# A change to a kernel

A Trainium2 kernel in Tile for eight cores. Each change is traced through the code before it is run; then its result is given, and at the end why.

## The inputs

From the reference program:

~~~python
kernel_name = 'mk_conv_seq_d1_conv_nchw64_c0af1e'
_drawn_inputs = setup_float32
def setup_float32(seed: int = 0):
    np.random.seed(seed)
    _w = jnp.asarray
    def _rec_inputs():
        import jax
        import jax.numpy as jnp
        _gk = jax.random.key(0)
        x = -0.000125 + 0.9999 * jax.random.normal(jax.random.fold_in(_gk, 1), (2, 64, 512, 512), jnp.float32)
        return x
    x = _rec_inputs()
    def _L0_conv_setup():
        import jax, jax.numpy as jnp
        import numpy as np
        from jax import lax
        _REC_LO = np.array([0.23037781330885523, 0.7148465705525415, 0.6308807679295904, -0.02798376941698385, -0.18703481171888114, 0.030841381835986965, 0.032883011666982945, -0.010597401784997278], dtype=np.float32)
        _DEC_LO = _REC_LO[::-1].copy()
        _DEC_HI = (_REC_LO * np.array([-1.0, 1.0] * 4, dtype=np.float32)).copy()
        _FLEN = 8
        _K = 0.1
        _LN_EPS = 1e-05
        def _dwt_last(x):
            pad = [(0, 0)] * (x.ndim - 1) + [(_FLEN - 1, _FLEN - 1)]
            xe = jnp.pad(x, pad, mode='symmetric')[..., 1:]
            L = xe.shape[-1]
            lhs = xe.reshape(-1, 1, L)
            rhs = jnp.stack([jnp.asarray(_DEC_LO[::-1]), jnp.asarray(_DEC_HI[::-1])])[:, None, :]
            y = lax.conv_general_dilated(lhs, rhs, window_strides=(2,), padding='VALID')
            y = y.reshape(x.shape[:-1] + (2, y.shape[-1]))
            return (y[..., 0, :], y[..., 1, :])
        def _dwt_axis(x, axis):
            x = jnp.swapaxes(x, axis, -1)
            a, d = _dwt_last(x)
            return (jnp.swapaxes(a, axis, -1), jnp.swapaxes(d, axis, -1))
        key = jax.random.key(0)
        k1, k2, k3 = jax.random.split(key, 3)
        B, C, H, W = (2, 64, 512, 512)
        x = jax.random.normal(k1, (B, C, H, W), dtype=jnp.float32)
        conv_w = jax.random.normal(k2, (C, C), dtype=jnp.float32) * (1.0 / np.sqrt(C))
        conv_b = jax.random.normal(k3, (C,), dtype=jnp.float32) * 0.01
        ln_w = jnp.ones((C,), dtype=jnp.float32)
        ln_b = jnp.zeros((C,), dtype=jnp.float32)
        return {'x': x, 'conv_w': conv_w, 'conv_b': conv_b, 'ln_w': ln_w, 'ln_b': ln_b}
    _L0_conv_all = _L0_conv_setup()
    _L0_conv_in = {k: v for k, v in _L0_conv_all.items() if k in ('conv_w', 'conv_b', 'ln_w', 'ln_b', )}
    del _L0_conv_all
    return {
        "x": x,
        "L0_conv_conv_w": _L0_conv_in["conv_w"],
        "L0_conv_conv_b": _L0_conv_in["conv_b"],
        "L0_conv_ln_w": _L0_conv_in["ln_w"],
        "L0_conv_ln_b": _L0_conv_in["ln_b"],
    }
def setup_float32(seed=0):
    import zlib
    import numpy as np
    out = dict(_drawn_inputs(seed))
    spreads = {'L0_conv_ln_w': (1.0, 0.2), 'L0_conv_ln_b': (0.0, 0.1)}
    factors = {'L0_conv_conv_b': 5.937}
    for name, (base, spread) in spreads.items():
        noise = np.random.default_rng([zlib.crc32(name.encode()), seed]).standard_normal(out[name].shape)
        drawn = base * np.exp(spread * noise) if base else spread * noise
        out[name] = jnp.asarray(drawn.astype(out[name].dtype))
    for name, factor in factors.items():
        out[name] = (out[name] * factor).astype(out[name].dtype)
    return out
def setup_inputs():
    return {k: jnp.asarray(v).astype(jnp.bfloat16) for k, v in setup_float32(0).items()}
~~~

## The kernel

This version passes the check below.

~~~python
import numpy as np
import ml_dtypes
from concourse import mybir, bass
from concourse.libnrt import get_dma_mask_from_physical, logical_to_physical_core_id, PhysicalAddress
BF = mybir.dt.bfloat16
F32 = mybir.dt.float32
A = mybir.AluOpType
AF = mybir.ActivationFunctionType
NPBF = ml_dtypes.bfloat16
NU = 9
NR = 2 * NU
SETS = 2
ORD = [1, 4, 2, 6, 5, 3, 7]
NW = 259
REC_LO = np.array([0.23037781330885523, 0.7148465705525415, 0.6308807679295904, -0.02798376941698385,
                   -0.18703481171888114, 0.030841381835986965, 0.032883011666982945, -0.010597401784997278], np.float32)
DEC_HI = REC_LO * np.array([-1.0, 1.0] * 4, np.float32)
FLO = REC_LO
FHI = DEC_HI[::-1].copy()
def input_shard_spec():
    return {}
def _dwt_matrix(filt):
    m = np.zeros((512, NW), np.float32)
    for i in range(NW):
        for t in range(8):
            r = 2 * i - 6 + t
            if r < 0:
                r = -1 - r
            if r > 511:
                r = 1023 - r
            m[r, i] += filt[t]
    return m
def _resize_matrix():
    m = np.zeros((NW, 512), np.float32)
    for h in range(512):
        y = (h + 0.5) * NW / 512 - 0.5
        f = int(np.floor(y))
        t = y - f
        m[min(max(f, 0), NW - 1), h] += 1 - t
        m[min(max(f + 1, 0), NW - 1), h] += t
    return m
PERM = [1, 0] + list(range(2, NU))
COMBO = [(0, 0), (0, 1)] + [(1, j) for j in range(4)] + [(2, j) for j in range(2, 6)] + [(3, j) for j in range(4, 8)] + [(4, 6), (4, 7)]
def _unit_tables(n):
    lo, hi, res = _dwt_matrix(FLO), _dwt_matrix(FHI), _resize_matrix()
    r0 = 16 * (n % 32)
    xs = min(max(r0 - 8, 0), 480)
    hs = int(np.floor((r0 + 0.5) * NW / 512 - 0.5))
    ma = np.zeros((4, 32, 4, 2, 10), np.float32)
    for q in range(10):
        i = hs + q
        if not 0 <= i < NW:
            continue
        for f, m in enumerate((lo, hi)):
            col = m[:, i]
            assert np.abs(col[xs:xs + 32]).sum() >= np.abs(col).sum() * 0.9999
            for cc in range(4):
                ma[cc, :, cc, f, q] = col[xs:xs + 32]
    co = np.zeros((64, 2, 16, 2), np.float32)
    tot = np.zeros(16)
    for ci, (p, j) in enumerate(COMBO):
        for hh in range(2):
            i = hs + 2 * p + hh
            if not 0 <= i < NW:
                continue
            for h in range(2):
                co[:, hh, ci, h] = res[i, r0 + 2 * j + h]
                tot[2 * j + h] += res[i, r0 + 2 * j + h]
    assert np.allclose(tot, 1.0, atol=1e-5)
    return ma.reshape(128, 80), co.reshape(128, 32), (n // 32, xs, r0)
def _tables():
    tma = np.zeros((8, 128, NU, 80), np.float32)
    tco = np.zeros((8, 128, NU, 32), np.float32)
    tof = np.zeros((8, NU * 3), np.int32)
    cache = {}
    for pid in range(8):
        for u in range(NU):
            n = 63 if pid == 0 else (pid - 1) * NU + PERM[u]
            if n not in cache:
                cache[n] = _unit_tables(n)
            ma, co, of = cache[n]
            tma[pid, :, u] = ma
            tco[pid, :, u] = co
            tof[pid, 3 * u:3 * u + 3] = of
    return tma.reshape(8, 128, NU * 80), tco.reshape(8, 128, NU * 32), tof
def _band_w():
    lo, hi = _dwt_matrix(FLO), _dwt_matrix(FHI)
    wb = np.zeros((128, 2, 4, 2, 67), np.float32)
    for k in range(4):
        for w in range(128):
            l = lo[128 * k + w, 64 * k:64 * k + 67]
            g = hi[128 * k + w, 64 * k:64 * k + 67]
            wb[w, 0, k, 0], wb[w, 0, k, 1] = g, -g
            wb[w, 1, k, 0], wb[w, 1, k, 1] = l, l
    return wb
CH = [(0, 128), (128, 128), (256, 3)]
def _band_r():
    res = _resize_matrix()
    rw = np.zeros((128, 3, 512), np.float32)
    rng = []
    for a, (s, n) in enumerate(CH):
        rw[:n, a] = res[s:s + n]
        nz = np.nonzero(np.abs(res[s:s + n]).sum(0))[0]
        rng.append((int(nz[0]), int(nz[-1]) + 1))
    return rw, rng
def kernel(tc, ins, outs):
    nc = tc.nc
    out = outs[0]
    x = ins["x"]
    pid = nc.partition_id()
    g = nc.gpsimd
    tma, tco, tof = _tables()
    rw, rng = _band_r()
    d_ma = nc.inline_tensor(tma.astype(NPBF), name="d_ma")
    d_co = nc.inline_tensor(tco.astype(NPBF), name="d_co")
    d_of = nc.inline_tensor(tof, name="d_of")
    d_wb = nc.inline_tensor(_band_w().reshape(128, -1).astype(NPBF), name="d_wb")
    d_rw = nc.inline_tensor(rw.reshape(128, -1).astype(NPBF), name="d_rw")
    selv = np.zeros((2, 64, 8, 8, 2), np.float32)
    for j in range(8):
        for h in range(2):
            selv[h, :, j, j, h] = 1.0 / 64
    d_sv = nc.inline_tensor(selv.reshape(128, 128).astype(NPBF), name="d_sv")
    lo2, hi2 = rng[2]
    NX = hi2 - lo2
    r3 = np.broadcast_to(rw[0:3, 2, lo2:hi2].T[None], (128, NX, 3)).reshape(128, NX * 3)
    d_r3 = nc.inline_tensor(np.ascontiguousarray(r3).astype(NPBF), name="d_r3")
    rsd = nc.dram_tensor("rsd", [NU, 8, 2, 512], BF, kind="Internal")
    cen = np.eye(64, dtype=np.float32) - 1.0 / 64
    d_ce = nc.inline_tensor(np.concatenate([cen, cen], 1).astype(NPBF), name="d_ce")
    arr = [[tc.alloc_semaphore(f"arr{s}_{r}") for r in range(1, 8)] for s in range(SETS)]
    credit = [[tc.alloc_semaphore(f"cr{s}_{r}") for r in range(1, 8)] for s in range(SETS)]
    got = [tc.alloc_semaphore(f"got{s}") for s in range(SETS)]
    NST = 4
    sent = [tc.alloc_semaphore(f"sent{j}") for j in range(NST)]
    from contextlib import ExitStack
    with ExitStack() as es:
        pool = es.enter_context(tc.sbuf_pool(name="sbuf", bufs=1))
        pxw = es.enter_context(tc.sbuf_pool(name="pxw", bufs=6))
        pxm = es.enter_context(tc.sbuf_pool(name="pxm", bufs=4))
        p2 = es.enter_context(tc.sbuf_pool(name="p2", bufs=2))
        p1 = es.enter_context(tc.sbuf_pool(name="p1", bufs=1))
        py = es.enter_context(tc.sbuf_pool(name="py", bufs=4))
        psa = es.enter_context(tc.psum_pool(name="psa", bufs=4))
        psb = es.enter_context(tc.psum_pool(name="psb", bufs=3))
        psv = es.enter_context(tc.psum_pool(name="psv", bufs=1))
        recv = [[pool.tile([128, 4, 512], BF, name=f"recv{s}_{r}") for r in range(1, 8)] for s in range(SETS)]
        stg = [pool.tile([128, 4, 512], BF, name=f"stg{j}") for j in range(NST)]
        ma = pool.tile([128, NU, 80], BF, name="ma")
        co = pool.tile([128, NU, 32], BF, name="co")
        of = pool.tile([1, NU * 3], mybir.dt.int32, name="of")
        wb = pool.tile([128, 2, 4, 2, 67], BF, name="wb")
        rwt = pool.tile([128, 2, 512], BF, name="rwt")
        sv = pool.tile([128, 8, 16], BF, name="sv")
        rt3 = pool.tile([128, NX, 3], BF, name="rt3")
        lnwh = pool.tile([128, 1], BF, name="lnwh")
        lnw = pool.tile([128, 1], F32, name="lnw")
        ce = pool.tile([64, 128], BF, name="ce")
        w64 = pool.tile([64, 64], BF, name="w64")
        wd1 = pool.tile([64, 64, 2], BF, name="wd1")
        wd2 = pool.tile([64, 2, 64], BF, name="wd2")
        cb = pool.tile([64, 1], BF, name="cb")
        w2 = pool.tile([128, 64], BF, name="w2")
        bd = pool.tile([128, 128], BF, name="bd")
        bc = pool.tile([128, 1], F32, name="bc")
        lnbh = pool.tile([128, 1], BF, name="lnbh")
        lnb = pool.tile([128, 1], F32, name="lnb")
        one = pool.tile([128, 1], F32, name="one")
        epst = pool.tile([128, 1], F32, name="epst")
        def setup_dma():
            q = nc.scalar
            q.dma_start(out=wb[:], in_=d_wb[:, :])
            q.dma_start(out=w64[:], in_=ins["L0_conv_conv_w"][:, :])
            q.dma_start(out=ce[:], in_=d_ce[:, :])
            q.dma_start(out=cb[:], in_=ins["L0_conv_conv_b"].rearrange("(c a) -> c a", a=1))
            q.dma_start(out=co[:], in_=d_co[bass.ds(pid, 1), :, :].rearrange("a p f -> (a p) f"))
            q.dma_start(out=rt3[:], in_=d_r3[:, :])
            q.dma_start(out=rwt[:], in_=d_rw[:, 0:1024])
            q.dma_start(out=sv[:], in_=d_sv[:, :])
            for h in range(2):
                q.dma_start(out=lnbh[64 * h:64 * h + 64], in_=ins["L0_conv_ln_b"].rearrange("(c a) -> c a", a=1))
                q.dma_start(out=lnwh[64 * h:64 * h + 64], in_=ins["L0_conv_ln_w"].rearrange("(c a) -> c a", a=1))
        def setup():
            nc.vector.memset(one[:], 1.0 + 1e-6)
            nc.vector.memset(epst[:], 1e-5)
            nc.vector.memset(bd[:], 0.0)
            for h in range(2):
                nc.vector.tensor_copy(wd1[:, :, h], w64[:])
                nc.vector.tensor_copy(wd2[:, h, :], w64[:])
            pw = psa.tile([128, 512], F32, name="pw", tag="a")
            nc.tensor.matmul(pw[:, 0:64], lhsT=wd1[:], rhs=ce[:, 0:64], start=True, stop=True)
            nc.vector.tensor_copy(w2[:], pw[:, 0:64])
            pw2 = psa.tile([128, 512], F32, name="pw2", tag="a")
            nc.tensor.matmul(pw2[:, 0:64], lhsT=wd2[:], rhs=ce[:, 0:64], start=True, stop=True)
            nc.vector.tensor_copy(bd[0:64, 0:64], pw2[0:64, 0:64])
            nc.vector.tensor_copy(bd[64:128, 64:128], pw2[64:128, 0:64])
            pw3 = psa.tile([128, 512], F32, name="pw3", tag="a")
            nc.tensor.matmul(pw3[:, 0:1], lhsT=ce[:], rhs=cb[:], start=True, stop=True)
            nc.vector.tensor_copy(bc[:], pw3[:, 0:1])
        def setup_late():
            nc.vector.tensor_copy(lnb[:], lnbh[:])
            nc.vector.tensor_copy(lnw[:], lnwh[:])
        def load(b, xs, r0, qs=(None,)):
            qs = [q or nc.sync for q in qs]
            xw = []
            for t in range(4):
                tl = pxw.tile([128, 4, 512], BF, name="xw")
                src = x.rearrange("b (t g cc) h w -> b t cc h g w", t=4, cc=4)[bass.ds(b, 1), t, :, bass.ds(xs, 32), :, :]
                for cc in range(4):
                    qs[cc % len(qs)].dma_start(out=tl[32 * cc:32 * cc + 32], in_=src[0, cc])
                xw.append(tl)
            xm = []
            for hf in range(2):
                tl = pxm.tile([128, 4, 512], BF, name="xm")
                src = x[bass.ds(b, 1), :, bass.ds(r0 + 8 * hf, 8), :].rearrange("b c (j two) w -> b two c j w", two=2)
                for h in range(2):
                    nc.sync.dma_start(out=tl[64 * h:64 * h + 64], in_=src[0, h])
                xm.append(tl)
            return xw, xm
        def build_g(u):
            G = p2.tile([128, 32, 64], BF, name="G")
            g.tensor_tensor(out=G[:], in0=w2[:, None, :].broadcast_to([128, 32, 64]),
                            in1=co[:, u, :, None].broadcast_to([128, 32, 64]), op=A.mult)
            return G
        class Unit:
            def __init__(self, u, xw, xm, G, emit):
                self.u, self.xw, self.xm, self.G, self.emit = u, xw, xm, G, emit
            def front(self):
                u, xw = self.u, self.xw
                P = p2.tile([128, 4, 10, 64, 2], BF, name="P")
                ei = 0
                for k in range(4):
                    for g0, gn in ((0, 6), (6, 5), (11, 5)):
                        pa = psa.tile([128, 512], F32, name="pa", tag="a")
                        for gi in range(gn):
                            gg = g0 + gi
                            nc.tensor.matmul(pa[:, 80 * gi:80 * gi + 80], lhsT=xw[gg // 4][:, gg % 4, 128 * k:128 * k + 128],
                                             rhs=ma[:, u, :], start=True, stop=True)
                        o = P[:, k, :, 4 * g0:4 * (g0 + gn), :].rearrange("w f c h -> w c f h")
                        i = pa[:, 0:80 * gn].rearrange("w (c f h) -> w c f h", f=10, h=2)
                        if ei % 2 == 0:
                            nc.scalar.activation(o, i, AF.Copy)
                        else:
                            nc.vector.tensor_copy(o, i)
                        ei += 1
                        yield
                s = p2.tile([128, 5, 256], BF, name="s")
                sR = p2.tile([128, 5, NX], BF, name="sR")
                self.s, self.sR = s, sR
                pe = psa.tile([128, 512], F32, name="pe", tag="a")
                pev = pe[:, 0:30].rearrange("m (p s w) -> m p s w", p=5, s=2)
                self.pev = pev
                R50 = float(np.sqrt(50.0))
                pus = []
                for p in range(5):
                    pu = psa.tile([128, 512], F32, name="pu", tag="a")
                    puv = pu[:].rearrange("m (s w) -> m s w", s=2)
                    pus.append(puv)
                    for k in range(4):
                        cols = 67 if k < 3 else 64
                        for f in range(2):
                            lhs = P[:, k, 5 * f + p]
                            if k > 0 and f == 0:
                                nc.tensor.matmul(puv[:, :, 64 * k:64 * k + 3], lhsT=lhs, rhs=wb[:, f, k, :, 0:3], start=False, stop=False)
                                nc.tensor.matmul(puv[:, :, 64 * k + 3:64 * k + cols], lhsT=lhs, rhs=wb[:, f, k, :, 3:cols], start=False, stop=False)
                            else:
                                nc.tensor.matmul(puv[:, :, 64 * k:64 * k + cols], lhsT=lhs, rhs=wb[:, f, k, :, 0:cols],
                                                 start=(k == 0 and f == 0), stop=(k == 3 and f == 1))
                            if k == 3:
                                nc.tensor.matmul(pev[:, p], lhsT=lhs, rhs=wb[:, f, k, :, 64:67], start=(f == 0), stop=(f == 1))
                    if p < 4:
                        if p % 2 == 0:
                            sq = p1.tile([128, 2, 2, 256], BF, name="sq")
                            q = p2.tile([128, 512], BF, name="q")
                            ln = p1.tile([128, 512], F32, name="ln")
                        h = p % 2
                        nc.scalar.activation(sq[:, h], puv, AF.Square, scale=R50)
                        if p == 2:
                            yield
                            nc.vector.tensor_tensor(out=s[:, 0], in0=pus[0][:, 0, :], in1=qp[:, 0:256], op=A.mult)
                            nc.vector.tensor_tensor(out=s[:, 1], in0=pus[1][:, 0, :], in1=qp[:, 256:512], op=A.mult)
                        yield
                        nc.vector.tensor_tensor(out=q[:, 256 * h:256 * h + 256], in0=sq[:, h, 0], in1=sq[:, h, 1], op=A.add)
                        if h == 1:
                            yield
                            nc.scalar.activation(ln[:], q[:], AF.Ln, bias=one[:])
                            yield
                            nc.scalar.activation(q[:], ln[:], AF.Exp, scale=-1.0)
                            qp = q
                            yield
                    else:
                        sq4 = p1.tile([128, 2, 272], BF, name="sq4")
                        q4 = p1.tile([128, 272], BF, name="q4")
                        ln4 = p1.tile([128, 272], F32, name="ln4")
                        self.q4, self.ln4, self.pu4 = q4, ln4, puv
                        nc.scalar.activation(sq4[:, :, 0:256], puv, AF.Square, scale=R50)
                        nc.scalar.activation(sq4[:, :, 256:271].rearrange("m s (p w) -> m p s w", w=3), pev, AF.Square, scale=R50)
                        yield
                        nc.vector.tensor_tensor(out=s[:, 2], in0=pus[2][:, 0, :], in1=qp[:, 0:256], op=A.mult)
                        nc.vector.tensor_tensor(out=s[:, 3], in0=pus[3][:, 0, :], in1=qp[:, 256:512], op=A.mult)
                        nc.vector.tensor_tensor(out=q4[:, 0:271], in0=sq4[:, 0, 0:271], in1=sq4[:, 1, 0:271], op=A.add)
                        yield
            def ext1(self):
                nc.scalar.activation(self.ln4[:, 0:271], self.q4[:, 0:271], AF.Ln, bias=one[:])
            def ext2(self):
                nc.scalar.activation(self.q4[:, 0:271], self.ln4[:, 0:271], AF.Exp, scale=-1.0)
            def ext3(self):
                nc.vector.tensor_tensor(out=self.s[:, 4], in0=self.pu4[:, 0, :], in1=self.q4[:, 0:256], op=A.mult)
                qe = p1.tile([128, 5, 3], F32, name="qe")
                self.qe = qe
                nc.vector.tensor_tensor(out=qe[:], in0=self.pev[:, :, 0, :],
                                        in1=self.q4[:, 256:271].rearrange("m (p w) -> m p w", w=3), op=A.mult)
            def ext4(self):
                me = p1.tile([128, 5, NX, 3], F32, name="me")
                self.me = me
                nc.vector.tensor_tensor(out=me[:], in0=self.qe[:, :, None, :].broadcast_to([128, 5, NX, 3]),
                                        in1=rt3[:, None, :, :].broadcast_to([128, 5, NX, 3]), op=A.mult)
            def ext5(self):
                with nc.allow_low_precision(reason="bf16 matmul operand"):
                    nc.vector.tensor_reduce(out=self.sR[:], in_=self.me[:], op=A.add, axis=mybir.AxisListType.X)
            def back(self):
                u, s, sR, G, xm = self.u, self.s, self.sR, self.G, self.xm
                T = p2.tile([128, 2, 1024], BF, name="T")
                exts = [self.ext1, self.ext2, self.ext3, self.ext4, self.ext5]
                for hf in range(2):
                    if hf == 1:
                        while len(exts) > 2:
                            exts.pop(0)()
                    for a, (c0, cn) in enumerate(CH[:2]):
                        pt = psb.tile([128, 512], F32, name="pt", tag="b")
                        for idx, (p, lo_, ln_, dst) in enumerate(
                                ((1, 2, 4, 0), (0, 0, 2, 0), (2, 6, 2, 2)) if hf == 0 else ((3, 10, 4, 0), (2, 8, 2, 0), (4, 14, 2, 2))):
                            nc.tensor.matmul(pt[:, 128 * dst:128 * (dst + ln_)], lhsT=s[:, p, c0:c0 + cn],
                                             rhs=G[:, 2 * lo_:2 * (lo_ + ln_), :], start=(idx == 0), stop=(idx == 2))
                        if a == 0:
                            nc.scalar.activation(T[:, a, 512 * hf:512 * hf + 512], pt[:], AF.Copy)
                        else:
                            nc.vector.tensor_copy(T[:, a, 512 * hf:512 * hf + 512], pt[:])
                        if exts:
                            exts.pop(0)()
                        yield
                while exts:
                    exts.pop(0)()
                pv = psv.tile([128, 512], F32, name="pv", tag="v")
                self.ys = []
                pend = []
                def flush(keep):
                    while len(pend) > keep:
                        kind, j, y, y2 = pend.pop(0)
                        jj = j % 4
                        if kind == 0:
                            nc.vector.tensor_tensor(out=y2[:, jj - 1:jj + 1], in0=y[:, jj - 1:jj + 1], in1=y[:, jj - 1:jj + 1], op=A.mult)
                        else:
                            nc.tensor.matmul(pv[0:16, :], lhsT=sv[:, j, :], rhs=y2[:, jj, :], start=(j == 0), stop=(j == 7))
                for hf in range(2):
                    y = py.tile([128, 4, 512], BF, name="y")
                    self.ys.append(y)
                    y2 = p2.tile([128, 4, 512], BF, name="y2")
                    for jj in range(4):
                        j = 4 * hf + jj
                        pyt = psb.tile([128, 512], F32, name="pyt", tag="b")
                        nc.tensor.matmul(pyt[:], lhsT=bd[:], rhs=xm[hf][:, jj, :], start=True, stop=False)
                        for a, (c0, cn) in enumerate(CH[:2]):
                            lo_, hi_ = rng[a]
                            nc.tensor.matmul(pyt[:, lo_:hi_], lhsT=T[:, a, 128 * j:128 * j + 128], rhs=rwt[:, a, lo_:hi_],
                                             start=False, stop=False)
                        cs = [ci for ci in range(16) if COMBO[ci][1] == j]
                        for ci in cs:
                            nc.tensor.matmul(pyt[:, lo2:hi2], lhsT=G[:, 2 * ci:2 * ci + 2, :], rhs=sR[:, COMBO[ci][0], :],
                                             start=False, stop=(ci == cs[-1]))
                        nc.scalar.activation(y[:, jj, :], pyt[:], AF.Identity, bias=bc[:])
                        yield
                        flush(4)
                        if jj % 2 == 1:
                            pend += [(0, j, y, y2), (1, j - 1, y, y2), (1, j, y, y2)]
                flush(4)
                yield
                flush(2)
                yield
                flush(0)
                yield
                lv = p1.tile([16, 512], F32, name="lv")
                rs = p1.tile([16, 512], BF, name="rs")
                nc.scalar.activation(lv[:], pv[0:16, :], AF.Ln, bias=epst[0:16])
                nc.scalar.activation(rs[:], lv[:], AF.Exp, scale=-0.5)
                nc.sync.dma_start(out=rsd[u].rearrange("j h w -> (j h) w"), in_=rs[:])
                R = p1.tile([128, 8, 512], BF, name="R")
                for h in range(2):
                    nc.sync.dma_start(out=R[64 * h:64 * h + 64], in_=rsd[u, None, :, h, :].broadcast_to([64, 8, 512]))
                self.R = R
                yield
            def tail(self):
                for hf in range(2):
                    st = self.emit.buf(hf)
                    for jj in (0, 2):
                        nc.vector.tensor_tensor(out=st[:, jj:jj + 2], in0=self.ys[hf][:, jj:jj + 2],
                                                in1=self.R[:, 4 * hf + jj:4 * hf + jj + 2], op=A.mult)
                        yield
                    nc.vector.tensor_scalar(st[:], st[:], lnw[:], lnb[:], op0=A.mult, op1=A.add)
                    nc.vector.tensor_scalar(st[:], st[:], 0.0, None, op0=A.max)
                    self.emit.done(hf, st)
                    yield
        def run(*gens):
            work = [[gen, cnt, 0, off, end] for gen, cnt, off, end in gens if gen is not None]
            while work:
                w = min(work, key=lambda e: e[3] + (e[4] - e[3]) * (e[2] + 1) / e[1])
                try:
                    next(w[0])
                    w[2] += 1
                except StopIteration:
                    work.remove(w)
        NF, NB, NT = 25, 16, 6
        def outd(n, hf, t):
            b = n // 32
            h0 = ((n % 32) * 16 + 8 * hf) // 2
            v = out.rearrange("b o (j two) w -> b two o j w", two=2)
            for two in range(2):
                nc.sync.dma_start(out=v[b, two, :, h0:h0 + 4, :], in_=t[64 * two:64 * two + 64])
        with tc.If(pid == 0) as cmp:
            def sig(rd, k):
                s = rd % SETS
                g.remote_sem_update_broadcast(credit[s][k], None, replica_group_size=8, release=[recv[s][k][:]])
            seq = [(rd, k - 1) for rd in range(NR) for k in ORD]
            D = 7 * SETS
            class Own:
                def buf(self, hf):
                    return stg[hf]
                def done(self, hf, st):
                    outd(63, hf, st)
            nc.scalar.preload_act_table_set("natural_log_exp_and_others")
            nc.scalar.dma_start(out=ma[:], in_=d_ma[bass.ds(pid, 1), :, :].rearrange("a p f -> (a p) f"))
            xw, xm = load(1, 480, 496)
            setup_dma()
            setup()
            setup_late()
            G = build_g(0)
            with tc.manual_schedule(engines={mybir.EngineType.Pool}):
                for i in range(min(D, len(seq))):
                    sig(*seq[i])
            own = Unit(0, xw, xm, G, Own())
            run((own.front(), NF, 0.0, 1.0))
            run((own.back(), NB, 0.0, 1.0))
            run((own.tail(), NT, 0.0, 1.0))
            with tc.manual_schedule(engines={mybir.EngineType.SP, mybir.EngineType.Pool}):
                for i, (rd, k) in enumerate(seq):
                    s = rd % SETS
                    with tc.tile_critical(done={(got[s], 1): [recv[s][k]]}):
                        nc.sync.clobber_nop([nc.sync.lower_ap(recv[s][k][:])])
                        nc.sync.wait_ge(arr[s][k], 8 * (rd // SETS + 1)).then_inc(got[s], 1)
                    outd(k * NU + PERM[rd // 2], rd % 2, recv[s][k])
                    if i + D < len(seq):
                        sig(*seq[i + D])
        with cmp.Else():
            def offs(u):
                v = [nc.values_load(of[0:1, 3 * u + t:3 * u + t + 1], engines=[mybir.EngineType.SP], min_val=0, max_val=m,
                                    skip_runtime_bounds_check_because="table constants")
                     for t, m in ((0, 1), (1, 480), (2, 496))]
                return v
            class Snd:
                def __init__(self, u):
                    self.u = u
                def buf(self, hf):
                    return stg[(2 * self.u + hf) % NST]
                def done(self, hf, st):
                    rd = 2 * self.u + hf
                    s = rd % SETS
                    sm = sent[rd % NST]
                    with tc.tile_critical(done={(sm, 8): [st] + recv[s]}):
                        for arm in g.switch_core_id(n=128):
                            me = arm.logical % 8
                            tgt = PhysicalAddress.from_phys(logical_to_physical_core_id(arm.logical - me))
                            if me == 0:
                                g.wait_ge(credit[s][0], 0)
                                continue
                            g.wait_ge(credit[s][me - 1], 2 * (rd // SETS + 1))
                            m0 = get_dma_mask_from_physical(arm.pa.phys, tgt.phys)
                            mask = (0x00FF if me % 2 == 0 else 0xFF00) if m0 == 0xFFFF else m0
                            g.remote_dma(recv[s][me - 1][:], st[:], arr[s][me - 1], sm, pid=tgt.pnc, routing_id=tgt.rid, dma_engine_mask=mask)
            units = [None] * NU
            def prep(u):
                units[u] = Unit(u, *load(*offs(u)), build_g(u), Snd(u))
            nc.scalar.preload_act_table_set("natural_log_exp_and_others")
            nc.scalar.dma_start(out=ma[:], in_=d_ma[bass.ds(pid, 1), :, :].rearrange("a p f -> (a p) f"))
            n1 = (pid * NU + (PERM[0] - NU)).with_bounds(min_val=PERM[0], max_val=6 * NU + PERM[0])
            k1 = n1 % 32
            l0 = load((n1 // 32).with_bounds(min_val=0, max_val=1), (k1 * 16 - 8).with_bounds(min_val=8, max_val=472),
                      (k1 * 16).with_bounds(min_val=16, max_val=480), qs=(nc.sync, nc.scalar))
            setup_dma()
            nc.sync.dma_start(out=of[:], in_=d_of[bass.ds(pid, 1), :])
            setup()
            units[0] = Unit(0, *l0, build_g(0), Snd(0))
            setup_late()
            ET = mybir.EngineType
            with tc.manual_schedule(engines={ET.PE, ET.Activation, ET.DVE, ET.Pool, ET.SP}):
                for u in range(NU + 2):
                    if u + 1 < NU:
                        prep(u + 1)
                    run((units[u].front() if u < NU else None, NF, 0.0, 1.0),
                        (units[u - 1].back() if 0 <= u - 1 < NU else None, NB, 0.0, 0.9 if u != 1 else 0.6),
                        (units[u - 2].tail() if 0 <= u - 2 < NU else None, NT, 0.45 if u != 2 else 0.1, 1.0))
        with tc.tile_critical():
            for s in range(SETS):
                for k in range(7):
                    g.wait_ge(credit[s][k], 2 * ((NR - s + SETS - 1) // SETS))
~~~

## The check

Each version is built for the chip and then run in the instruction-level simulator with its race detector on. The run must end, and the outputs must be finite and agree with the reference within bounds. A version can fail by a data race, a semaphore race, a deadlock, NaN or inf, wrong values, a read of memory that it has not written, or a refusal by the build. The simulator fills memory that was never written with NaN and refuses most reads of bytes that still belong to an earlier tile. Tile gives a tile its slot at its first write; tiles of one tag take their slots in the order in which the code first writes them, while other ready work may be reordered; a deadlock over slots is found when the kernel is built. The race detector takes semaphore waits and drains, with what follows from them, as order. Queue order serves between TensorE's matmuls and transposes, except in the row-tile case below; on another engine it does not order a compute instruction's write after an earlier compute instruction's read, whatever the distance. It also counts as data races, when nothing orders them, two engines on one PSUM bank and 32-partition quadrant, reads included; two matmuls from different row tiles of one tiling mode into one bank and quadrant; and two Pool instructions in which different Q7 cores both read or both write the same 16 partitions, the cores being counted from each operand's start partition. A wait on an engine's compute instruction covers its earlier compute instructions. Most reads of SBUF or PSUM bytes last written under another tensor's name are refused, padding included.

## Change 1, to the kernel above

~~~diff
--- before.py
+++ after.py
@@ -39,6 +39,7 @@
         m[min(max(f, 0), NW - 1), h] += 1 - t
         m[min(max(f + 1, 0), NW - 1), h] += t
     return m
+GT = [(0, 6), (6, 5), (11, 5)]
 PERM = [1, 0] + list(range(2, NU))
 COMBO = [(0, 0), (0, 1)] + [(1, j) for j in range(4)] + [(2, j) for j in range(2, 6)] + [(3, j) for j in range(4, 8)] + [(4, 6), (4, 7)]
 def _unit_tables(n):
@@ -136,13 +137,15 @@
     from contextlib import ExitStack
     with ExitStack() as es:
         pool = es.enter_context(tc.sbuf_pool(name="sbuf", bufs=1))
-        pxw = es.enter_context(tc.sbuf_pool(name="pxw", bufs=6))
+        pxw = es.enter_context(tc.sbuf_pool(name="pxw", bufs=4))
         pxm = es.enter_context(tc.sbuf_pool(name="pxm", bufs=4))
         p2 = es.enter_context(tc.sbuf_pool(name="p2", bufs=2))
         p1 = es.enter_context(tc.sbuf_pool(name="p1", bufs=1))
         py = es.enter_context(tc.sbuf_pool(name="py", bufs=4))
-        psa = es.enter_context(tc.psum_pool(name="psa", bufs=4))
-        psb = es.enter_context(tc.psum_pool(name="psb", bufs=3))
+        psa = es.enter_context(tc.psum_pool(name="psa", bufs=2))
+        psu = es.enter_context(tc.psum_pool(name="psu", bufs=2))
+        pse = es.enter_context(tc.psum_pool(name="pse", bufs=1))
+        psb = es.enter_context(tc.psum_pool(name="psb", bufs=2))
         psv = es.enter_context(tc.psum_pool(name="psv", bufs=1))
         recv = [[pool.tile([128, 4, 512], BF, name=f"recv{s}_{r}") for r in range(1, 8)] for s in range(SETS)]
         stg = [pool.tile([128, 4, 512], BF, name=f"stg{j}") for j in range(NST)]
@@ -203,11 +206,11 @@
         def load(b, xs, r0, qs=(None,)):
             qs = [q or nc.sync for q in qs]
             xw = []
-            for t in range(4):
-                tl = pxw.tile([128, 4, 512], BF, name="xw")
-                src = x.rearrange("b (t g cc) h w -> b t cc h g w", t=4, cc=4)[bass.ds(b, 1), t, :, bass.ds(xs, 32), :, :]
+            for g0, gn in GT:
+                tl = pxw.tile([128, 6, 512], BF, name="xw")
+                src = x.rearrange("b (g cc) h w -> b cc h g w", cc=4)[bass.ds(b, 1), :, bass.ds(xs, 32), g0:g0 + gn, :]
                 for cc in range(4):
-                    qs[cc % len(qs)].dma_start(out=tl[32 * cc:32 * cc + 32], in_=src[0, cc])
+                    qs[cc % len(qs)].dma_start(out=tl[32 * cc:32 * cc + 32, 0:gn], in_=src[0, cc])
                 xw.append(tl)
             xm = []
             for hf in range(2):
@@ -225,16 +228,16 @@
         class Unit:
             def __init__(self, u, xw, xm, G, emit):
                 self.u, self.xw, self.xm, self.G, self.emit = u, xw, xm, G, emit
-            def front(self):
+            def stage_a(self):
                 u, xw = self.u, self.xw
                 P = p2.tile([128, 4, 10, 64, 2], BF, name="P")
+                self.P = P
                 ei = 0
-                for k in range(4):
-                    for g0, gn in ((0, 6), (6, 5), (11, 5)):
+                for t, (g0, gn) in enumerate(GT):
+                    for k in range(4):
                         pa = psa.tile([128, 512], F32, name="pa", tag="a")
                         for gi in range(gn):
-                            gg = g0 + gi
-                            nc.tensor.matmul(pa[:, 80 * gi:80 * gi + 80], lhsT=xw[gg // 4][:, gg % 4, 128 * k:128 * k + 128],
+                            nc.tensor.matmul(pa[:, 80 * gi:80 * gi + 80], lhsT=xw[t][:, gi, 128 * k:128 * k + 128],
                                              rhs=ma[:, u, :], start=True, stop=True)
                         o = P[:, k, :, 4 * g0:4 * (g0 + gn), :].rearrange("w f c h -> w c f h")
                         i = pa[:, 0:80 * gn].rearrange("w (c f h) -> w c f h", f=10, h=2)
@@ -244,18 +247,17 @@
                             nc.vector.tensor_copy(o, i)
                         ei += 1
                         yield
+            def stage_b(self):
+                P = self.P
                 s = p2.tile([128, 5, 256], BF, name="s")
                 sR = p2.tile([128, 5, NX], BF, name="sR")
                 self.s, self.sR = s, sR
-                pe = psa.tile([128, 512], F32, name="pe", tag="a")
+                pe = pse.tile([128, 512], F32, name="pe", tag="e")
                 pev = pe[:, 0:30].rearrange("m (p s w) -> m p s w", p=5, s=2)
-                self.pev = pev
                 R50 = float(np.sqrt(50.0))
-                pus = []
                 for p in range(5):
-                    pu = psa.tile([128, 512], F32, name="pu", tag="a")
+                    pu = psu.tile([128, 512], F32, name="pu", tag="u")
                     puv = pu[:].rearrange("m (s w) -> m s w", s=2)
-                    pus.append(puv)
                     for k in range(4):
                         cols = 67 if k < 3 else 64
                         for f in range(2):
@@ -268,64 +270,34 @@
                                                  start=(k == 0 and f == 0), stop=(k == 3 and f == 1))
                             if k == 3:
                                 nc.tensor.matmul(pev[:, p], lhsT=lhs, rhs=wb[:, f, k, :, 64:67], start=(f == 0), stop=(f == 1))
-                    if p < 4:
-                        if p % 2 == 0:
-                            sq = p1.tile([128, 2, 2, 256], BF, name="sq")
-                            q = p2.tile([128, 512], BF, name="q")
-                            ln = p1.tile([128, 512], F32, name="ln")
-                        h = p % 2
-                        nc.scalar.activation(sq[:, h], puv, AF.Square, scale=R50)
-                        if p == 2:
-                            yield
-                            nc.vector.tensor_tensor(out=s[:, 0], in0=pus[0][:, 0, :], in1=qp[:, 0:256], op=A.mult)
-                            nc.vector.tensor_tensor(out=s[:, 1], in0=pus[1][:, 0, :], in1=qp[:, 256:512], op=A.mult)
-                        yield
-                        nc.vector.tensor_tensor(out=q[:, 256 * h:256 * h + 256], in0=sq[:, h, 0], in1=sq[:, h, 1], op=A.add)
-                        if h == 1:
-                            yield
-                            nc.scalar.activation(ln[:], q[:], AF.Ln, bias=one[:])
-                            yield
-                            nc.scalar.activation(q[:], ln[:], AF.Exp, scale=-1.0)
-                            qp = q
-                            yield
-                    else:
-                        sq4 = p1.tile([128, 2, 272], BF, name="sq4")
-                        q4 = p1.tile([128, 272], BF, name="q4")
-                        ln4 = p1.tile([128, 272], F32, name="ln4")
-                        self.q4, self.ln4, self.pu4 = q4, ln4, puv
-                        nc.scalar.activation(sq4[:, :, 0:256], puv, AF.Square, scale=R50)
-                        nc.scalar.activation(sq4[:, :, 256:271].rearrange("m s (p w) -> m p s w", w=3), pev, AF.Square, scale=R50)
-                        yield
-                        nc.vector.tensor_tensor(out=s[:, 2], in0=pus[2][:, 0, :], in1=qp[:, 0:256], op=A.mult)
-                        nc.vector.tensor_tensor(out=s[:, 3], in0=pus[3][:, 0, :], in1=qp[:, 256:512], op=A.mult)
-                        nc.vector.tensor_tensor(out=q4[:, 0:271], in0=sq4[:, 0, 0:271], in1=sq4[:, 1, 0:271], op=A.add)
-                        yield
-            def ext1(self):
-                nc.scalar.activation(self.ln4[:, 0:271], self.q4[:, 0:271], AF.Ln, bias=one[:])
-            def ext2(self):
-                nc.scalar.activation(self.q4[:, 0:271], self.ln4[:, 0:271], AF.Exp, scale=-1.0)
-            def ext3(self):
-                nc.vector.tensor_tensor(out=self.s[:, 4], in0=self.pu4[:, 0, :], in1=self.q4[:, 0:256], op=A.mult)
+                    n = 256 if p < 4 else 271
+                    sq = p2.tile([128, 2, 272], BF, name="sq")
+                    q = p2.tile([128, 272], BF, name="q")
+                    ln = p2.tile([128, 272], F32, name="ln")
+                    nc.scalar.activation(sq[:, :, 0:256], puv, AF.Square, scale=R50)
+                    if p == 4:
+                        nc.scalar.activation(sq[:, :, 256:271].rearrange("m s (p w) -> m p s w", w=3), pev, AF.Square, scale=R50)
+                    yield
+                    nc.vector.tensor_tensor(out=q[:, 0:n], in0=sq[:, 0, 0:n], in1=sq[:, 1, 0:n], op=A.add)
+                    yield
+                    nc.scalar.activation(ln[:, 0:n], q[:, 0:n], AF.Ln, bias=one[:])
+                    yield
+                    nc.scalar.activation(q[:, 0:n], ln[:, 0:n], AF.Exp, scale=-1.0)
+                    yield
+                    nc.vector.tensor_tensor(out=s[:, p], in0=puv[:, 0, :], in1=q[:, 0:256], op=A.mult)
                 qe = p1.tile([128, 5, 3], F32, name="qe")
-                self.qe = qe
-                nc.vector.tensor_tensor(out=qe[:], in0=self.pev[:, :, 0, :],
-                                        in1=self.q4[:, 256:271].rearrange("m (p w) -> m p w", w=3), op=A.mult)
-            def ext4(self):
                 me = p1.tile([128, 5, NX, 3], F32, name="me")
-                self.me = me
-                nc.vector.tensor_tensor(out=me[:], in0=self.qe[:, :, None, :].broadcast_to([128, 5, NX, 3]),
+                nc.vector.tensor_tensor(out=qe[:], in0=pev[:, :, 0, :], in1=q[:, 256:271].rearrange("m (p w) -> m p w", w=3), op=A.mult)
+                yield
+                nc.vector.tensor_tensor(out=me[:], in0=qe[:, :, None, :].broadcast_to([128, 5, NX, 3]),
                                         in1=rt3[:, None, :, :].broadcast_to([128, 5, NX, 3]), op=A.mult)
-            def ext5(self):
+                yield
                 with nc.allow_low_precision(reason="bf16 matmul operand"):
-                    nc.vector.tensor_reduce(out=self.sR[:], in_=self.me[:], op=A.add, axis=mybir.AxisListType.X)
+                    nc.vector.tensor_reduce(out=sR[:], in_=me[:], op=A.add, axis=mybir.AxisListType.X)
             def back(self):
                 u, s, sR, G, xm = self.u, self.s, self.sR, self.G, self.xm
                 T = p2.tile([128, 2, 1024], BF, name="T")
-                exts = [self.ext1, self.ext2, self.ext3, self.ext4, self.ext5]
                 for hf in range(2):
-                    if hf == 1:
-                        while len(exts) > 2:
-                            exts.pop(0)()
                     for a, (c0, cn) in enumerate(CH[:2]):
                         pt = psb.tile([128, 512], F32, name="pt", tag="b")
                         for idx, (p, lo_, ln_, dst) in enumerate(
@@ -336,11 +308,7 @@
                             nc.scalar.activation(T[:, a, 512 * hf:512 * hf + 512], pt[:], AF.Copy)
                         else:
                             nc.vector.tensor_copy(T[:, a, 512 * hf:512 * hf + 512], pt[:])
-                        if exts:
-                            exts.pop(0)()
                         yield
-                while exts:
-                    exts.pop(0)()
                 pv = psv.tile([128, 512], F32, name="pv", tag="v")
                 self.ys = []
                 pend = []
@@ -409,7 +377,7 @@
                     w[2] += 1
                 except StopIteration:
                     work.remove(w)
-        NF, NB, NT = 25, 16, 6
+        NA, NF, NB, NT = 13, 23, 17, 7
         def outd(n, hf, t):
             b = n // 32
             h0 = ((n % 32) * 16 + 8 * hf) // 2
@@ -438,7 +406,8 @@
                 for i in range(min(D, len(seq))):
                     sig(*seq[i])
             own = Unit(0, xw, xm, G, Own())
-            run((own.front(), NF, 0.0, 1.0))
+            run((own.stage_a(), NA, 0.0, 1.0))
+            run((own.stage_b(), NF, 0.0, 1.0))
             run((own.back(), NB, 0.0, 1.0))
             run((own.tail(), NT, 0.0, 1.0))
             with tc.manual_schedule(engines={mybir.EngineType.SP, mybir.EngineType.Pool}):
@@ -492,12 +461,13 @@
             setup_late()
             ET = mybir.EngineType
             with tc.manual_schedule(engines={ET.PE, ET.Activation, ET.DVE, ET.Pool, ET.SP}):
-                for u in range(NU + 2):
-                    if u + 1 < NU:
+                def gen(i, f, *r):
+                    return (getattr(units[i], f)() if 0 <= i < NU else None,) + r
+                for u in range(NU + 3):
+                    if 1 <= u + 1 < NU:
                         prep(u + 1)
-                    run((units[u].front() if u < NU else None, NF, 0.0, 1.0),
-                        (units[u - 1].back() if 0 <= u - 1 < NU else None, NB, 0.0, 0.9 if u != 1 else 0.6),
-                        (units[u - 2].tail() if 0 <= u - 2 < NU else None, NT, 0.45 if u != 2 else 0.1, 1.0))
+                    run(gen(u, "stage_a", NA, 0.0, 1.0), gen(u - 1, "stage_b", NF, 0.0, 1.0),
+                        gen(u - 2, "back", NB, 0.0, 0.9), gen(u - 3, "tail", NT, 0.4, 1.0))
         with tc.tile_critical():
             for s in range(SETS):
                 for k in range(7):
~~~

### Trace

**Step 1. The hunks in order.**
- `GT` is a new module constant, `[(0, 6), (6, 5), (11, 5)]`.
- Pools: `pxw` goes 6 to 4 slots; `psa` 4 to 2, new `psu` 2, new `pse` 1, `psb` 3 to 2. `pxm`, `p2`, `p1` and `py` keep their counts.
- `load` makes three `xw` tiles of `[128, 6, 512]`, filled in `0:gn`, instead of four of `[128, 4, 512]`.
- `front` splits into `stage_a` (writes `P`, loop order now t then k) and `stage_b` (reads `P`, uses `pe` tag "e", `pu` tag "u", `sq`/`q`/`ln` in `p2`).
- The five `ext` methods move into `stage_b`; `back` loses its calls to them.
- The counts become `NA, NF, NB, NT = 13, 23, 17, 7`.
- Core 0 runs the four generators in turn.
- The workers' loop runs `range(NU + 3)` with `stage_a(u)`, `stage_b(u-1)`, `back(u-2)`, `tail(u-3)`.

**Step 2. Space.** PSUM banks are 2 + 2 + 1 + 2 + 1 = 8, which is all that exist. `pxw` is 4 × 6144 = 24576 bytes per partition, equal to 6 × 4096. The former `sq`, `q`, `ln`, `sq4`, `q4`, `ln4` took about 8.9 KB, and the new three take about 5.4 KB. Nothing grows.

**Step 3. Indices and contents of `xw`.** Does a matmul read unwritten columns of a 6-wide tile? The read is `xw[t][:, gi, ...]` with gi < gn, and the DMA fills `0:gn`, so column 5 of the 5-wide groups is never touched. Group `g0 + gi` holds channels 4(g0+gi)+cc, and the output slice `4 * g0:4 * (g0 + gn)` matches. The source `src[0, cc]` is `[32, gn, 512]`, equal to its destination.

**Step 4. `stage_b` values.** For p < 4, n = 256, and `sq[:, 0, 0:256]` is written by the Square. For p = 4 the columns 256:271 come from `pev`, so all 271 are written. After the loop `q` is the p = 4 tile, so `q[:, 256:271]` is right. Each VectorE product has at most one PSUM input. In `pe`, each p does f = 0 with start and f = 1 without, adjacent on TensorE for that bank. The PSUM page of the Trainium skill says that a first matmul clears bits and not data, so earlier p columns keep finished sums. Values hold.

**Step 5. `xw` slots.** Three tiles per unit over four slots: unit 0 takes 0, 1, 2; unit 1 takes 3, 0, 1; unit 2 takes 2, 3, 0; unit 3 takes 1, 2, 3. Unit 2's last tile needs slot 0 back from unit 1's second tile, read in `stage_a(1)` in the same trip, u = 1. Unit 3 needs unit 1's third tile and unit 2's first two, read by `stage_a(2)` at u = 2. These waits point to work that does not need the loads behind them.

**Step 6. `P`, `s`, `y`.** `P(u)` lives two trips in two slots. `s(u-1)` is written in trip u into the slot of `s(u-3)`, read by `back(u-3)` in trip u-1. `y(u-2)` takes the slots of `y(u-4)`, whose tail ran in trip u-1. These fit.

**Step 7. `xm` slots.** The load at trip u is for unit u+1, but `xm` is read by `back(u-2)`. Units u-2 to u+1 are then all live, 8 tiles in `pxm` with `bufs=4`. Unit 0 takes slots 0, 1; unit 1 takes 2, 3; unit 2 needs 0, 1 again; unit 3 needs 2, 3.
- Trip 1, `prep(2)`: the `xm(2)` DMAs on SP wait for `back(0)`, traced in trip 2.
- Trip 2, `prep(3)`: the `xm(3)` DMAs wait for `back(1)`, traced in trip 3.

Is this only a stall? SP is in `tc.manual_schedule(engines={ET.PE, ET.Activation, ET.DVE, ET.Pool, ET.SP})`, so its instructions stay in traced order and whatever follows `xm(3)` waits too.

**Step 8. What follows on SP.** In trip 2, after `prep(3)`, the end of `back(0)` issues `nc.sync.dma_start(out=rsd[u]...)` and the two DMAs into `R`. They are on SP behind `xm(3)`. Trip 2 itself can end on the other engines: `back(0)` has its `xm(0)`, there is no tail, and `xw(3)` precedes `xm(3)`. So `R(0)` waits for the second `xm(1)` tile to be released, that is, for `back(1)` to finish its j = 7 matmul.

**Step 9. Trip 3, order by `run`.** The key of `tail(0)` is 0.4 + 0.6·n/7, so its first step is at 0.486. The key of `back(1)` is 0.9·n/17: its ninth step is at 0.476 and its tenth at 0.529. Steps 1 to 4 make `T`, and steps 5 to 12 make j = 0 to 7. So j = 4 is traced before the first tail step, and j = 5 after it.

The first tail step is the VectorE `tensor_tensor` with `in1=self.R[...]`, which waits for `R(0)`. The tenth step of `back(1)` begins after the yield of j = 4 with `flush(4)`. `pend` then holds six entries (three added at jj = 1, three at jj = 3), so two are popped: the VectorE product into `y2`, then `matmul(pv[0:16, :], ... rhs=y2[:, jj, :])`. Only then comes the matmul of j = 5, which reads `xm[1]`.

**Step 10. The cycle.** VectorE is held at the tail product, waiting for `R(0)`. The `y2` product is behind it on VectorE. The `pv` matmul on TensorE waits for that product, and the j = 5 to 7 matmuls are behind it. They hold the second `xm(1)` tile. `xm(3)` half 1 waits for that slot on SP, and `R(0)` is behind it on SP. The circle closes with no timing in it. Could VectorE or SP be reordered? Both engines are named in the manual schedule. Could `R(0)` go by another queue? Both halves use `nc.sync`.

**Step 11. The other places.** `G` in `p2` has two slots and the same stretched life: `build_g(u+1)` on Pool waits for `back(u-1)` in the next trip, with the sends queued behind it. This adds lag, and need not close a circle on its own. `R` with one slot waits for `tail(u-3)`, which does not need the new `R`. Core 0 runs a single unit and has no such reuse, but it waits for arrivals from the workers.

**Step 12. Weighing.** No wrong value or race was found in the printed lines. The circle through `xm(3)`, `R(0)`, `tail(0)` and `back(1)` holds for every schedule that respects the manual order, and it arises over slots, so it should be met while the kernel is built. The forecast is a deadlock, from a pipeline deepened by one stage while `pxm` kept four slots.

Verdict before the run: it deadlocks (chance of passing: 4 in 100).

### Result

The version deadlocked.

~~~text
concourse.bass_interp.DeadlockException: Deadlock detected!
Tile G_2016 (needed by I-2017, InstTensorTensor from kernel.py::225) is waiting for a slot of tag 'G' (without tag= or offset=, a tile's tag is its name) of pool 'p2' (bufs=2); all of that tag's slots are held by G_1655, G_1776.
Tile xm_2013 (needed by I-2014, InstDMACopy from kernel.py::220) is waiting for a slot of tag 'xm' (without tag= or offset=, a tile's tag is its name) of pool 'pxm' (bufs=4); all of that tag's slots are held by xm_1652, xm_1770, xm_1773, xm_2010.
If the tiles on a line above must be live at the same time, raise bufs= for their tag or give some of them another tag.
Core 0, ins I-2015, InstDMACopy from kernel.py::220 deadlocked waiting for instruction I-2014, InstDMACopy from kernel.py::220 to start in instruction I-2015
Core 0, ins I-2310, InstDMACopy from kernel.py::354 deadlocked waiting for instruction I-2015, InstDMACopy from kernel.py::220 to start in instruction I-2310
Core 0, ins I-2312, InstDMACopy from kernel.py::357 deadlocked waiting for instruction I-2310, InstDMACopy from kernel.py::354 to complete in instruction I-2312
Core 0, ins I-2313, InstDMACopy from kernel.py::357 deadlocked waiting for instruction I-2310, InstDMACopy from kernel.py::354 to complete in instruction I-2313
Core 0, ins I-2313, InstDMACopy from kernel.py::357 deadlocked waiting for instruction I-2312, InstDMACopy from kernel.py::357 to start in instruction I-2313
Core 0, ins I-2329, InstTensorLoad from kernel.py::424 deadlocked waiting for instruction I-2313, InstDMACopy from kernel.py::357 to start in instruction I-2329
Core 0, ins I-2332, InstTensorLoad from kernel.py::424 deadlocked waiting for instruction I-2329, InstTensorLoad from kernel.py::424 to start in instruction I-2332
Core 0, ins I-2335, InstTensorLoad from kernel.py::424 deadlocked waiting for instruction I-2332, InstTensorLoad from kernel.py::424 to start in instruction I-2335
[cut]
~~~

## Trying a fix

Steps 7 to 10 found it: `xm_2013` is `xm(3)` half 1, waiting for `xm_1652`, `xm(1)` half 1. `G_2016`, held by `G_1655` and `G_1776`, is step 11's lag. Loading `xm` and building `G` one trip later cures both without more SBUF.

~~~diff
--- before.py
+++ after.py
@@ -204,5 +204,5 @@
             nc.vector.tensor_copy(lnb[:], lnbh[:])
             nc.vector.tensor_copy(lnw[:], lnwh[:])
-        def load(b, xs, r0, qs=(None,)):
+        def load_w(b, xs, qs=(None,)):
             qs = [q or nc.sync for q in qs]
             xw = []
@@ -213,4 +213,6 @@
                     qs[cc % len(qs)].dma_start(out=tl[32 * cc:32 * cc + 32, 0:gn], in_=src[0, cc])
                 xw.append(tl)
+            return xw
+        def load_m(b, r0):
             xm = []
             for hf in range(2):
@@ -220,5 +222,7 @@
                     nc.sync.dma_start(out=tl[64 * h:64 * h + 64], in_=src[0, h])
                 xm.append(tl)
-            return xw, xm
+            return xm
+        def load(b, xs, r0, qs=(None,)):
+            return load_w(b, xs, qs), load_m(b, r0)
         def build_g(u):
             G = p2.tile([128, 32, 64], BF, name="G")
@@ -448,5 +452,9 @@
             units = [None] * NU
             def prep(u):
-                units[u] = Unit(u, *load(*offs(u)), build_g(u), Snd(u))
+                b, xs, r0 = offs(u)
+                units[u] = Unit(u, load_w(b, xs), (b, r0), None, Snd(u))
+            def late(u):
+                t = units[u]
+                t.xm, t.G = load_m(*t.xm), build_g(u)
             nc.scalar.preload_act_table_set("natural_log_exp_and_others")
             nc.scalar.dma_start(out=ma[:], in_=d_ma[bass.ds(pid, 1), :, :].rearrange("a p f -> (a p) f"))
@@ -467,4 +475,6 @@
                     if 1 <= u + 1 < NU:
                         prep(u + 1)
+                    if 1 <= u < NU:
+                        late(u)
                     run(gen(u, "stage_a", NA, 0.0, 1.0), gen(u - 1, "stage_b", NF, 0.0, 1.0),
                         gen(u - 2, "back", NB, 0.0, 0.9), gen(u - 3, "tail", NT, 0.4, 1.0))
~~~

In trip u, `xm(u)` and `G(u)` now wait for `back(u-2)` of that same trip. `tail(u-3)` needs `R(u-3)`, issued in the trip before, so the circle is open. Unit 0 is still prepared before the loop, units 1 to 8 by `late`. No tile grows. The new risk is that `b` and `r0` stay in SP registers for one more trip; a race the deadlock hid is also possible. Passing is likelier than not. Chance of passing: 80 in 100.

The patched version passed the check.

The run confirms that `late` removes the deadlock and that no fault in the check was hidden behind it; the patched version was not run on a chip. The patch cures the fault. In written order it gives up one trip of lead for `xm` and `G`, and `b` and `r0` live longer. At u = 1 neither waits, their slots being free. Six `pxm` slots and three for `G` would open the circle too, but they take 12288 more bytes per partition. The printed tiles already take about 206,800 of the roughly 212,992 usable, so something else would have to shrink first; this was not run.

## Why change 1 failed

The rule, from the code and the message: a wait for a slot blocks everything behind it on an engine kept in written order, so the reader that frees the slot must need nothing from behind that wait.

Before the change, `back(u-1)` read `xm(u-1)` in the same trip as `prep(u + 1)`, and the `R` that the tail of that trip needed had been queued in the trip before.

On a chip. The build stops while the instructions are being ordered, so no program exists and nothing reaches a chip.

The trace in hindsight. The forecast was right, by the real cause. Steps 7 to 10 decided it, and their recounts agree: 0.4 + 0.6/7 = 0.486, 0.9·9/17 = 0.476, 0.9·10/17 = 0.529, and six pending entries flushed down to four. One clause of step 8 is too wide: trip 2 cannot end on Pool, where `build_g(3)` waits for a slot of `G` that `back(1)` frees only in trip 3, as step 11 says in general. The circle does not rest on that clause. The message confirms the `xm` wait and the SP queue behind it; the VectorE and TensorE links rest on the code. Whether `G` alone would lock, which step 11 left open, was not run: the patched version moves `build_g` into `late` together with `load_m`.

To carry over. When a software pipeline gains a stage, recount for each tag how many units are live between the load and its last reader. Where a load waits for a later trip, list what stands behind it on an engine under a manual schedule, and check whether that last reader needs any of it.
